# A change to a kernel

A Trainium2 kernel in raw Bass. Each change is traced through the code before it is run; then its result is given, and at the end why.

## The inputs

From the reference program:

~~~python
kernel_name = 'mk_conv_preact_d1_conv_nchw384_r2_6287c4'
_drawn_inputs = setup_inputs
def setup_inputs(seed: int=0):
    np.random.seed(seed)
    _w = jnp.asarray
    def _rec_inputs():
        import jax
        import jax.numpy as jnp
        _gk = jax.random.key(seed)
        x = -0.0001538 + 1 * jax.random.normal(jax.random.fold_in(_gk, 1), (16, 192, 32, 32), jnp.float32)
        return x
    x = _rec_inputs()
    def _L0_conv_setup():
        import jax, jax.numpy as jnp
        import numpy as np
        DIM = 192
        DIM_HEAD = 32
        NUM_HEAD = DIM // DIM_HEAD
        SCALE = DIM_HEAD ** (-0.5)
        key = jax.random.key(seed)
        k1, k2, k3, k4 = jax.random.split(key, 4)
        x = jax.random.normal(k1, (16, DIM, 32, 32), dtype=jnp.float32)
        qkv_w = jax.random.normal(k2, (3 * DIM, DIM), dtype=jnp.float32) * DIM ** (-0.5)
        proj_w = jax.random.normal(k3, (DIM, DIM), dtype=jnp.float32) * DIM ** (-0.5)
        proj_b = jax.random.normal(k4, (DIM,), dtype=jnp.float32) * 0.01
        return {'x': x, 'qkv_w': qkv_w, 'proj_w': proj_w, 'proj_b': proj_b}
    _L0_conv_all = _L0_conv_setup()
    _L0_conv_in = {k: v for k, v in _L0_conv_all.items() if k in ('qkv_w', 'proj_w', 'proj_b')}
    del _L0_conv_all
    return {'x': x, 'L0_conv_qkv_w': _L0_conv_in['qkv_w'], 'L0_conv_proj_w': _L0_conv_in['proj_w'], 'L0_conv_proj_b': _L0_conv_in['proj_b']}
def setup_inputs(seed=0):
    import zlib
    import numpy as np
    out = dict(_drawn_inputs(seed))
    spreads = {}
    factors = {'L0_conv_proj_b': 6.007}
    for name, (base, spread) in spreads.items():
        noise = np.random.default_rng([zlib.crc32(name.encode()), seed]).standard_normal(out[name].shape)
        drawn = base * np.exp(spread * noise) if base else spread * noise
        out[name] = jnp.asarray(drawn.astype(out[name].dtype))
    for name, factor in factors.items():
        out[name] = (out[name] * factor).astype(out[name].dtype)
    return out
~~~

## The kernel

This version passes the check below. Parts that the changes do not touch are left out, as marked.

~~~python
from contextlib import ExitStack
from math import sqrt
import numpy as np
import concourse.bass as bass
from concourse import mybir
F32 = mybir.dt.float32
F16 = mybir.dt.float16
ALU = mybir.AluOpType
ACT = mybir.ActivationFunctionType
AX_X = mybir.AxisListType.X
BATCH = 16
C = 192
H = W = 32
N = H * W
HEADS = 6
D = C // HEADS
GROUPS = 32
GROUP = C // GROUPS
EPS = 1e-5
SCALE = D ** -0.5
P = 128
HALF = 512
HALVES = N // HALF
TILES = N // P
PAIRS = HEADS // 2
SLOTS = PAIRS * TILES
CB = C - P
SCORE_UNITS = 4
SCORE_BANKS = 3
MAX_BANKS = 3
MAX_UNITS = SCORE_UNITS * SLOTS // MAX_BANKS
RING = 4
PAIR_RING = 4
OM = C // 2
STACK = 3 * D
SHIFTED = STACK + 2
SHIFT = 2.0 ** 15
LIMIT = 8192.0
XHAT_MAX = sqrt(GROUP * N)
PROJ_LIMIT = 64.0
LEAD = 12
SHIFT_SLOTS = {5: 1, 13: 2, 21: 0}
STATS_AT = ((16, 1), (16, 3), (17, 1), (17, 3))
STATS_OUT_SLOT, STATS_IN_SLOT = 18, 20
AGGREGATE_AT = (22, 2)
RSTD_SLOT = 23
NORM_OUT_SLOT, NORM_IN_SLOT = 0, 1
XHAT_AT = ((3, 3), (4, 1), (5, 3), (6, 1), (6, 3), (7, 3), (9, 1), (9, 3))
XLO_SLOTS = (8, 10)
QK_FIRST_SLOTS = (12, 13, 14, 15, 16, 17)
QK_SECOND_SLOTS = (17, 19, 22)
V_SECOND_SLOTS = (14, 15, 18, 20)
V_SLOTS = (7, 8, 11, 14)
QK_SLOTS = (12, 15, 19)
QK_LATE_SLOTS = (3, 4, 6)
PROJ_SLOTS = (16, 17, 20, 22)
SUMS_SLOTS = {10: 0, 18: 1, 2: 2}
EXTRA_SLOTS = (*SHIFT_SLOTS, *V_SLOTS, *QK_SLOTS, *QK_LATE_SLOTS, *PROJ_SLOTS, *SUMS_SLOTS)
assert len(set(EXTRA_SLOTS)) == len(EXTRA_SLOTS)
STACK_SLOTS = {7: 0, 9: 1, 11: 2}
QK_READERS = ((0, 1), (0, 2), (1, 2))
LOAD_SLOT = 10
PAIR = 2
PAIRS_A_HEAD = TILES // PAIR
BIAS_AT = ((10, 1), (11, 3))
QUAD_AT = 1
ADDED = (2, 4, 8, 10)
READY = (2, 6, 8, 10)
HEADS_TAKEN = TILES
SUMS_SPREAD = TILES + 4
INVERTED = TILES + 5
INV_SPREAD = TILES + 6
INV_GATHERED = TILES + 7
DIVIDED = TILES + 10
MOVED = (23, 21, 21)
VALUES_UNIT, HEADS_UNIT = 2, 3
STATS = 4
GROUP_STEPS = 3
XHAT = 8
LO = 2
MOVE = 16
ATTN_MOVES = 4
STACK_MOVES = 6
class Step:
    def __init__(self, b, at, extras):
        self.b = b
        self.parity = at % 2
        self.attend = 0 <= at < BATCH
        self.follow = 0 <= at + 1 < BATCH
        self.project_in = 0 <= at + 2 < BATCH
        self.take_stats = 0 <= at + 3 < BATCH
        self.tail = 0 <= at - 1 < BATCH
        self.qk_slots = {-2: QK_FIRST_SLOTS, -1: QK_SECOND_SLOTS}.get(at, QK_SLOTS)
        self.v_slots = V_SECOND_SLOTS if at == -1 else V_SLOTS
        self.late = at >= 0 and self.follow
        self.extras = extras
    def extra(self, s):
        if s in SHIFT_SLOTS and (self.follow if SHIFT_SLOTS[s] == 0 else self.attend):
            return "shift", SHIFT_SLOTS[s]
        if self.follow and s in self.v_slots:
            return "v", self.v_slots.index(s)
        if self.project_in and s in self.qk_slots:
            return "qk", self.qk_slots.index(s)
        if self.late and s in QK_LATE_SLOTS:
            return "qk", len(QK_SLOTS) + QK_LATE_SLOTS.index(s)
        if self.tail and s in PROJ_SLOTS:
            return "proj", PROJ_SLOTS.index(s)
        if s in SUMS_SLOTS and (self.tail if SUMS_SLOTS[s] == PAIRS - 1 else self.attend):
            return "sums", SUMS_SLOTS[s]
        return None
    def maxed(self, s):
        if s < SLOTS - LEAD:
            return (self.b, self.parity, s + LEAD) if self.attend else None
        return (self.b + 1, 1 - self.parity, s + LEAD - SLOTS) if self.follow else None
    def shifted(self, pair):
        return (self.b + 1, 1 - self.parity) if pair == 0 else (self.b, self.parity)
    def summed(self, pair):
        return self.b - 1 if pair == PAIRS - 1 else self.b
    def made(self, i):
        return (self.b + 2, self.parity) if i < len(self.qk_slots) else (self.b + 1, 1 - self.parity)
    def ordinal(self, slot):
        return self.extras + sum(self.extra(s) is not None for s in range(slot))
    def due(self, s, offset, every):
        at = s - offset
        if at % every == 0 and at >= 0 and self.attend:
            return [(self.b, self.parity, at // every)]
        if at % every == 0 and -SLOTS <= at < 0 and self.tail:
            return [(self.b - 1, 1 - self.parity, (at + SLOTS) // every)]
        return []
    def moved(self, s):
        return [x for p in range(PAIRS) for x in self.due(s, MOVED[p], TILES) if x[2] == p]
SPREAD = 4 * HALF // P
SETUP = 19
def run_steps(step):
    extras = 0
    for at in range(-3, BATCH + 1):
        st = Step(at, at, extras)
        step(st)
        extras = st.ordinal(SLOTS)
def due(count):
    return count > 0
def group_norm_attention(nc, x, qkv_wT, proj_wT, proj_b, identity, out):
    with ExitStack() as ctx:
        def sb(name, shape, dt):
            return ctx.enter_context(nc.sbuf_tensor(name, shape, dt))
        def psum(name, shape):
            return ctx.enter_context(nc.psum_tensor(name, shape, F32))
        def sem(name):
            return ctx.enter_context(nc.semaphore(name))
        scores_ps = psum("scores_ps", [P, SCORE_BANKS, HALF])
        max_ps = psum("max_ps", [P, MAX_BANKS, HALF])
        extra_ps = psum("extra_ps", [P, HALF])
        heads_ps = psum("heads_ps", [P, HALF])
# ... lines 154 to 158 left out
        xhat_a_hi = sb("xhat_a_hi", [P, 2, N], F16)
        xhat_a_lo = sb("xhat_a_lo", [P, 2, N], F16)
        xhat_b = sb("xhat_b", [P, 2, N], F16)
        xhat = sb("xhat", [P, 2, N], F32)
        x_sb = sb("x_sb", [P, 2, N], F32)
        qk_hi = sb("qk_hi", [P, 3, N], F16)
        qk_lo = sb("qk_lo", [P, 3, N], F16)
        heads_sb = sb("heads_sb", [P, 2, HALF], F32)
# ... lines 167 to 169 left out
        inv_rows = nc.dram_tensor("inv_rows", (4, HALF), F32, kind="Internal").ap()
# ... lines 171 to 182 left out
        w_hi = sb("w_hi", [P, 2, 3 * C], F16)
        w_lo = sb("w_lo", [P, 2, 3 * C], F16)
        wp_hi = sb("wp_hi", [P, 2, C], F16)
        wp_lo = sb("wp_lo", [P, 2, C], F16)
        bias = sb("bias", [OM, 2], F32)
# ... lines 188 to 194 left out
        half_stats = sb("half_stats", [P, 2, HALVES, 6], F32)
        stats_rows = nc.dram_tensor("stats_rows", (C, 6 * HALVES), F32, kind="Internal").ap()
        group_stats = sb("group_stats", [GROUPS, GROUP * 6 * HALVES], F32)
        group_mv = sb("group_mv", [GROUPS, 2], F32)
        var_eps = sb("var_eps", [GROUPS, 1], F32)
        neg_mu = sb("neg_mu", [GROUPS, 1], F32)
        minus_half = sb("minus_half", [GROUPS, 1], F32)
        group_norm = sb("group_norm", [GROUPS, 2], F32)
        norm_rows = nc.dram_tensor("norm_rows", (C, 2), F32, kind="Internal").ap()
        chan_norm = sb("chan_norm", [P, 2, 2], F32)
        half_max = sb("half_max", [P, 2, TILES, HALVES], F32)
        neg_max = sb("neg_max", [P, 2 * TILES], F32)
        shift_rows = sb("shift_rows", [2 * TILES, 2, P], F16)
        const_loaded = sem("const_loaded")
        setup = sem("setup")
        l1_ready = sem("l1_ready")
        shift_set = sem("shift_set")
        x_loaded = sem("x_loaded")
        stats_step = sem("stats_step")
        stats_out = sem("stats_out")
        stats_in = sem("stats_in")
        stats_seen = sem("stats_seen")
        group_step = sem("group_step")
        rstd_step = sem("rstd_step")
        norm_out = sem("norm_out")
        norm_in = sem("norm_in")
        xhat_ready = sem("xhat_ready")
# ... lines 222 to 226 left out
        qk_hi_ready = sem("qk_hi_ready")
# ... lines 228 to 244 left out
        attn_moved = sem("attn_moved")
        res_loaded = sem("res_loaded")
        y_stored = sem("y_stored")
        block = ctx.enter_context(nc.Block())
        @block.sync
        def _(sp):
            def load_x(j):
                sp.dma_start(x_sb[:, 0, :], x[j, 0:P, :]).then_inc(x_loaded, MOVE)
                for r in range(2):
                    sp.dma_start(x_sb[CB * r:CB * (r + 1), 1, :], x[j, P:C, :]).then_inc(x_loaded, MOVE)
            load_x(0)
            sp.dma_start(w_f32[:, 0, :], qkv_wT[0:P, :]).then_inc(const_loaded, MOVE)
            for r in range(2):
# ... lines 258 to 260 left out
                sp.dma_start(wp_f32[CB * r:CB * (r + 1), 1, :], proj_wT[P:C, :]).then_inc(const_loaded, MOVE)
            sp.dma_start(bias[:, :], proj_b).then_inc(const_loaded, MOVE)
            sp.dma_start(ident[:, :], identity).then_inc(const_loaded, MOVE)
            sp.sem_inc(y_stored, MOVE)
            def stack_pair(par, p):
                for stack, row, parts in ((q_stack, 2 * D * p, (qk_hi, qk_lo, qk_hi)),
                                          (k_stack, C + 2 * D * p, (qk_hi, qk_hi, qk_lo))):
                    for n, part in enumerate(parts):
                        sp.dma_start(stack[D * n:D * (n + 1), par, 2 * p:2 * p + 2, :],
                                     part[row % P:row % P + 2 * D, row // P, :]).then_inc(stacked[p], MOVE)
            def step(st):
                b = st.b
                for s in range(SLOTS):
                    if st.project_in and s == NORM_OUT_SLOT:
                        sp.wait_ge(rstd_step, 2 * (b + 3))
                        sp.dma_start(norm_rows[:, :].rearrange("(g c) k -> g c k", c=GROUP),
                                     group_norm[:, :].unsqueeze(1).broadcast_to([GROUPS, GROUP, 2])
                                     ).then_inc(norm_out, MOVE)
                    if st.project_in and s == NORM_IN_SLOT:
                        sp.wait_ge(norm_out, MOVE * (b + 3))
                        sp.dma_start(chan_norm[:, 0, :], norm_rows[0:P, :]).then_inc(norm_in, MOVE)
                        for r in range(2):
                            sp.dma_start(chan_norm[CB * r:CB * (r + 1), 1, :],
                                         norm_rows[P:C, :]).then_inc(norm_in, MOVE)
                    if st.take_stats and s == STATS_OUT_SLOT:
                        sp.wait_ge(stats_step, STATS * (b + 4))
                        for t, rows in enumerate((P, CB)):
                            sp.dma_start(stats_rows[P * t:P * t + rows, :],
                                         half_stats[0:rows, t, :, :].rearrange("p a b -> p (a b)")
                                         ).then_inc(stats_out, MOVE)
                    if st.take_stats and s == STATS_IN_SLOT:
                        sp.wait_ge(stats_out, 2 * MOVE * (b + 4))
                        sp.dma_start(group_stats[:, :],
                                     stats_rows[:, :].rearrange("(g c) k -> g (c k)", c=GROUP)
                                     ).then_inc(stats_in, MOVE)
                    if s == QK_FIRST_SLOTS[-1] + 1 and not st.follow and st.project_in:
                        sp.wait_ge(extra_freed, st.ordinal(s))
                        for p in range(PAIRS):
                            stack_pair(st.parity, p)
                    if s in STACK_SLOTS and st.late:
                        sp.wait_ge(extra_freed, st.ordinal(QK_LATE_SLOTS[-1]) + 1)
                        stack_pair(1 - st.parity, STACK_SLOTS[s])
# ... lines 303 to 336 left out
                        sp.wait_ge(y_stored, MOVE * b)
                        sp.dma_start(x_res[:, :, :],
                                     x[b - 1, :, :].rearrange("(t p) n -> p t n", p=OM)).then_inc(res_loaded, MOVE)
                    if s == LOAD_SLOT and st.project_in and b + 3 < BATCH:
                        sp.wait_ge(xhat_ready, XHAT * (b + 3))
                        load_x(b + 3)
                    if s == SLOTS - 1 and st.tail:
                        sp.wait_ge(extra_freed, st.ordinal(PROJ_SLOTS[-1]) + 1)
                        sp.dma_start(out[b - 1, :, :].rearrange("(t p) n -> p t n", p=OM),
# ... lines 346 to 349 left out
        def _(pe):
# ... lines 351 to 357 left out
            def row_max(st, s, u):
                j, par, s = st.maxed(s)
                p, tile = divmod(s, TILES)
                a, half = divmod(u, 2)
                h = 2 * p + a
                turn, bank = divmod(SCORE_UNITS * s + u, MAX_BANKS)
                g = MAX_UNITS * j + turn
                if tile == 0 and u == 0:
                    pe.wait_ge(stacked[p], MOVE * STACK_MOVES * (j + 1))
                if due(g):
                    pe.wait_ge(max_read[bank], g)
                pe.matmul(max_ps[:, bank, :], q_stack[0:STACK, par, h, P * tile:P * (tile + 1)],
                          k_stack[0:STACK, par, h, HALF * half:HALF * (half + 1)],
                          start=True, stop=True).then_inc(max_filled[bank], 1)
            def fill(st, s, part):
                kind, i = st.extra(s)
                g = st.ordinal(s)
                if part == 0 and due(g):
                    pe.wait_ge(extra_freed, g)
                last = None
                if kind == "shift" and part == 0:
                    pe.wait_ge(neg_max_ready, PAIRS * st.shifted(i)[0] + i + 1)
                    last = pe.transpose(extra_ps[0:2 * TILES, 0:P], neg_max[:, :], ident[:, :])
                elif kind == "qk":
                    t, half = divmod(i, 2)
                    j, par = st.made(i)
                    if i == 0 and part == 0:
                        pe.wait_ge(xlo_ready, LO * (j + 1))
                    o, n = slice(P * t, P * (t + 1)), slice(HALF * half, HALF * (half + 1))
                    last = product(part, extra_ps[:, :], w_hi[:, :, o], w_lo[:, :, o], xhat_a_hi[:, par, n],
                                   xhat_a_lo[:, par, n], xhat_b[:, par, n])
                elif kind == "v":
                    par, o = 1 - st.parity, slice(2 * C, 3 * C)
# ... lines 391 to 416 left out
            def product(part, to, hi, lo, a_hi, a_lo, b):
                if part == 0:
                    pe.matmul(to, hi[:, 0, :], a_hi, start=True, stop=False)
                    pe.matmul(to, lo[:, 0, :], a_hi, start=False, stop=False)
                    pe.matmul(to, hi[:, 0, :], a_lo, start=False, stop=False)
                    return None
                pe.matmul(to, hi[:, 1, :], b, start=False, stop=False)
                return pe.matmul(to, lo[:, 1, :], b, start=False, stop=True)
# ... lines 425 to 451 left out
            def step(st):
                for s in range(SLOTS):
                    for u in range(SCORE_UNITS):
                        if st.attend:
                            score(st, s, u)
                        if u == VALUES_UNIT:
                            if s == 0 and st.tail:
                                weigh(st.b - 1, 1 - st.parity, SLOTS - 1)
                            elif s > 0 and st.attend:
                                weigh(st.b, st.parity, s - 1)
                        if u >= 2 and st.extra(s) is not None:
                            fill(st, s, u - 2)
                        if st.maxed(s) is not None:
                            row_max(st, s, u)
            run_steps(step)
        @block.scalar
        def _(act):
            def take(st, s):
# ... lines 470 to 473 left out
                if kind == "qk":
                    t, half = divmod(i, 2)
                    if half == 0 and due(st.made(i)[0]):
                        for p in QK_READERS[t]:
                            act.wait_ge(stacked[p], MOVE * STACK_MOVES * st.made(i)[0])
                    nc.scalar.copy(qk_hi[:, t, HALF * half:HALF * (half + 1)],
                                   extra_ps[:, :]).then_inc(qk_hi_ready, 1)
                elif kind == "v":
                    nc.scalar.copy(v_sb[:, 1 - st.parity, 2 * i:2 * i + 2, :].rearrange("p t c -> p (t c)"),
                                   extra_ps[:, 0:2 * C]).then_inc(extra_freed, 1)
# ... lines 484 to 488 left out
            def add_bias(st, t):
                if t == 0:
                    act.wait_ge(res_loaded, MOVE * st.b)
                nc.scalar.activation(x_res[:, t, :], x_res[:, t, :], ACT.Identity,
                                     bias=bias[:, t:t + 1]).then_inc(res_biased, 1)
            def split_heads(st, s):
                for j, par, p in st.due(s, DIVIDED + 1, TILES):
                    k = PAIRS * j + p
                    act.wait_ge(divided, k + 1)
                    if due(k):
                        act.wait_ge(attn_moved, MOVE * ATTN_MOVES * k)
                    nc.scalar.copy(heads_hi[:, :], heads_out[:, :]).then_inc(heads_hi_ready, 1)
            def normalise(st, k):
                t, hi, half = k // 4, k // 2 % 2, k % 2
                if k == 0:
                    act.wait_ge(norm_in, 3 * MOVE * (st.b + 3))
                    if due(st.b + 2):
                        act.wait_ge(xlo_ready, LO * (st.b + 2))
                n = slice(HALF * half, HALF * (half + 1))
                to = (xhat[:, t, n], (xhat_a_hi, xhat_b)[t][:, st.parity, n])[hi]
                nc.scalar.activation(to, x_sb[:, t, n], ACT.Identity, bias=chan_norm[:, t, 1:2],
                                     scale=chan_norm[:, t, 0:1]).then_inc(xhat_ready, 1)
            def copy_heads(st, s):
                for j, par, p in st.due(s, HEADS_TAKEN, TILES):
                    k = PAIRS * j + p
                    act.wait_ge(heads_done, TILES * (k + 1))
                    if due(k - 1):
                        act.wait_ge(divided, k - 1)
                    nc.scalar.copy(heads_sb[:, (par + p) % 2, :], heads_ps[:, :]).then_inc(heads_taken, 1)
            def between(st, s, u):
                if u == 1:
                    split_heads(st, s)
                if st.project_in and (s, u) in XHAT_AT:
                    normalise(st, XHAT_AT.index((s, u)))
                if u == HEADS_UNIT:
                    copy_heads(st, s)
                if st.tail and (s, u) in BIAS_AT:
                    add_bias(st, BIAS_AT.index((s, u)))
            def step(st):
                for s in range(SLOTS):
                    take(st, s)
                    if st.attend:
                        for u in range(SCORE_UNITS):
                            a, half = divmod(u, 2)
                            g = SCORE_UNITS * (SLOTS * st.b + s) + u
                            if u == 0 and due(SLOTS * st.b + s - RING + 1):
                                act.wait_ge(heads_done, SLOTS * st.b + s - RING + 1)
                                was, q = divmod((s - RING) // PAIR, PAIRS_A_HEAD)
                                act.wait_ge(pairs_added, ADDED[-1] * (PAIRS * st.b + was) + ADDED[q])
                            act.wait_ge(scores_ready, g + 1)
                            nc.scalar.activation(probs[:, a, s % RING, HALF * half:HALF * (half + 1)],
                                                 scores_ps[:, u_bank(s, u), :], ACT.Exp,
                                                 scale=exp_scale[:, 0:1]).then_inc(probs_ready, 1)
                            between(st, s, u)
                    else:
                        for u in range(SCORE_UNITS):
                            between(st, s, u)
            run_steps(step)
        @block.gpsimd
        def _(pool):
            nc.gpsimd.memset(k_stack[STACK:SHIFTED, :, :, :], SHIFT).then_inc(shift_set, 1)
            def step(st):
                for s in range(SLOTS):
                    if st.project_in and s == XLO_SLOTS[0]:
                        pool.wait_ge(xhat_ready, XHAT * (st.b + 2) + XHAT // 2)
                        nc.gpsimd.tensor_tensor(xhat_a_lo[:, st.parity, :], xhat[:, 0, :],
                                                xhat_a_hi[:, st.parity, :], ALU.subtract).then_inc(xlo_ready, 1)
                    if st.project_in and s == XLO_SLOTS[1]:
                        pool.wait_ge(xhat_ready, XHAT * (st.b + 3))
                        if st.attend:
                            was, q = divmod(s // PAIR - 1, PAIRS_A_HEAD)
                            pool.wait_ge(pairs_added, READY[-1] * (PAIRS * st.b + was) + READY[q])
                        else:
                            pool.wait_ge(xlo_ready, 2 * (st.b + 2) + 1)
                        nc.gpsimd.tensor_tensor(xhat_b[CB:P, st.parity, :], xhat[CB:P, 1, :],
                                                xhat_b[CB:P, st.parity, :], ALU.subtract).then_inc(xlo_ready, 1)
                        pool.wait_ge(xlo_ready, 2 * (st.b + 3))
                    for j, par, p in st.due(s, DIVIDED, TILES):
                        k = PAIRS * j + p
                        pool.wait_ge(inv_broadcast, MOVE * (k + 1))
                        if due(k):
                            pool.wait_ge(heads_lo_ready, k)
                        nc.gpsimd.tensor_tensor(heads_out[:, :], heads_sb[:, (par + p) % 2, :], inv_sb[:, :],
                                                ALU.mult).then_inc(divided, 1)
                    for j, par, p in st.due(s, DIVIDED + 2, TILES):
                        k = PAIRS * j + p
                        pool.wait_ge(heads_hi_ready, k + 1)
                        nc.gpsimd.tensor_tensor(heads_lo[:, :], heads_out[:, :], heads_hi[:, :],
                                                ALU.subtract).then_inc(heads_lo_ready, 1)
                    if st.attend and s % PAIR == 1:
                        p, q = divmod(s // PAIR, PAIRS_A_HEAD)
                        k = PAIRS * st.b + p
                        for a in range(2):
                            pool.wait_ge(probs_ready, SCORE_UNITS * (SLOTS * st.b + s) + 2 * (a + 1))
                            if a == 0 and q == QUAD_AT and due(k):
                                pool.wait_ge(extra_filled, st.ordinal(s - 1) + 1)
                            nc.gpsimd.tensor_tensor(prob_pairs[:, a, q, :],
                                                    probs[:, a, (s - 1) % RING, :],
                                                    probs[:, a, s % RING, :], ALU.add).then_inc(pairs_added, 1)
                        if q == QUAD_AT:
                            for a in range(2):
                                pool.wait_ge(pairs_added, ADDED[-1] * k + ADDED[q] + a - 1)
                                nc.gpsimd.tensor_tensor(prob_pairs[:, a, q, :], prob_pairs[:, a, q, :],
                                                        prob_pairs[:, a, q - 1, :],
                                                        ALU.add).then_inc(pairs_added, 1)
                    if st.take_stats and s == RSTD_SLOT:
                        pool.wait_ge(group_step, GROUP_STEPS * (st.b + 4))
                        if due(st.b + 3):
                            pool.wait_ge(norm_out, MOVE * (st.b + 3))
                        nc.gpsimd.tensor_tensor(group_norm[:, 0:1], var_eps[:, :], minus_half[:, :],
                                                ALU.pow).then_inc(rstd_step, 1)
                        pool.wait_ge(rstd_step, 2 * (st.b + 3) + 1)
                        nc.gpsimd.tensor_tensor(group_norm[:, 1:2], neg_mu[:, :], group_norm[:, 0:1],
                                                ALU.mult).then_inc(rstd_step, 1)
            run_steps(step)
        @block.vector
        def _(dve):
            def half_statistics(b, n):
                t, half = divmod(n, 2)
                if n == 0:
                    dve.wait_ge(x_loaded, MOVE * 3 * (b + 4))
                    if due(b + 3):
                        dve.wait_ge(stats_out, 2 * MOVE * (b + 3))
                nc.vector.bn_stats(half_stats[:, t, half, :],
                                   x_sb[:, t, HALF * half:HALF * (half + 1)]).then_inc(stats_step, 1)
            def statistics(b):
                dve.wait_ge(stats_in, MOVE * (b + 4))
                if due(b + 3):
                    dve.wait_ge(rstd_step, 2 * (b + 3))
                dve.sem_inc(stats_seen, 1)
                nc.vector.bn_aggr(group_mv[:, :], group_stats[:, :]).then_inc(group_step, 1)
                dve.wait_ge(group_step, GROUP_STEPS * (b + 3) + 1)
                nc.vector.tensor_scalar(var_eps[:, :], group_mv[:, 1:2], EPS, None,
                                        ALU.add).then_inc(group_step, 1)
                nc.vector.tensor_scalar(neg_mu[:, :], group_mv[:, 0:1], -1.0, None,
                                        ALU.mult).then_inc(group_step, 1)
            nc.vector.memset(minus_half[:, :], -0.5)
            nc.vector.memset(ones[:, :], 1.0).then_inc(setup, 1)
            for n in range(2 * HALVES):
                half_statistics(-3, n)
            dve.wait_ge(const_loaded, MOVE * 8)
            for t in range(2):
                for w, absolute in ((w_f32, w_abs), (wp_f32, wp_abs)):
                    nc.vector.scalar_tensor_tensor(out=absolute[:, t, :], in0=w[:, t, :], scalar=-1.0,
                                                   in1=w[:, t, :], op0=ALU.mult,
                                                   op1=ALU.max).then_inc(setup, 1)
            statistics(-3)
            dve.wait_ge(l1_ready, 1)
            nc.vector.tensor_reduce(l1_max[:, 0:2], scores_ps[:, 0:2, 0:C], AX_X, ALU.max).then_inc(setup, 1)
            nc.vector.tensor_reduce(l1_max[:, 2:3], max_ps[:, 0, 0:C], AX_X, ALU.max).then_inc(setup, 1)
# ... lines 639 to 660 left out
            nc.vector.tensor_tensor(w_lo[:, :, :], w_f32[:, :, :], w_hi[:, :, :], ALU.subtract).then_inc(setup, 1)
            nc.vector.tensor_tensor(wp_lo[:, :, :], wp_f32[:, :, :], wp_hi[:, :, :],
                                    ALU.subtract).then_inc(setup, 1)
            def row_max(st, s, u):
                j, par, s = st.maxed(s)
                p, tile = divmod(s, TILES)
                a, half = divmod(u, 2)
                k = PAIRS * j + p
                turn, bank = divmod(SCORE_UNITS * s + u, MAX_BANKS)
                dve.wait_ge(max_filled[bank], MAX_UNITS * j + turn + 1)
                if tile == 0 and u == 0 and due(k):
                    dve.wait_ge(neg_max_ready, k)
                nc.vector.tensor_reduce(half_max[:, a, tile, half:half + 1], max_ps[:, bank, :], AX_X,
                                        ALU.max).then_inc(max_read[bank], 1)
            def read(st, s):
# ... lines 676 to 700 left out
                elif kind == "qk":
                    t, half = divmod(i, 2)
                    n = slice(HALF * half, HALF * (half + 1))
                    dve.wait_ge(qk_hi_ready, 6 * st.made(i)[0] + i + 1)
                    nc.vector.tensor_tensor(qk_lo[:, t, n], extra_ps[:, :], qk_hi[:, t, n],
                                            ALU.subtract).then_inc(extra_freed, 1)
            def step(st):
                for s in range(SLOTS):
                    for u in range(SCORE_UNITS):
                        if u == 0 and s > 0 and st.extra(s - 1) is not None:
                            read(st, s - 1)
                        if st.take_stats and st.project_in and (s, u) in STATS_AT:
                            half_statistics(st.b, STATS_AT.index((s, u)))
                        if st.take_stats and st.project_in and (s, u) == AGGREGATE_AT:
                            statistics(st.b)
                        if st.maxed(s) is not None:
                            row_max(st, s, u)
                    for j, par, p in st.due(s, INVERTED, TILES):
                        k = PAIRS * j + p
                        dve.wait_ge(sums_spread_out, MOVE * (k + 1))
                        if due(k):
                            dve.wait_ge(inv_gathered, MOVE * k)
                        nc.vector.reciprocal(inv_spread[:, :], sums_spread[:, :]).then_inc(inverted, 1)
                    if st.maxed(s) is not None and st.maxed(s)[2] % TILES == TILES - 1:
                        j, par, at = st.maxed(s)
                        for bank in range(MAX_BANKS):
                            dve.wait_ge(max_read[bank], MAX_UNITS * j
                                        + (SCORE_UNITS * (at + 1) - bank + MAX_BANKS - 1) // MAX_BANKS)
                        nc.vector.tensor_reduce(neg_max[:, :],
                                                half_max[:, :, :, :].rearrange("p a t h -> p (a t) h"),
                                                AX_X, ALU.max, negate=True).then_inc(neg_max_ready, 1)
            run_steps(step)
def u_bank(s, u):
    return (SCORE_UNITS * s + u) % SCORE_BANKS
def kernel(x, L0_conv_qkv_w, L0_conv_proj_w, L0_conv_proj_b):
# ... lines 736 to 747 left out
    ins = [nc.dram_tensor(name, a.shape, mybir.dt.from_np(a.dtype), kind="ExternalInput").ap()
           for name, a in arrays.items()]
    out = nc.dram_tensor("out", (BATCH, C, N), F32, kind="ExternalOutput").ap()
# ... lines 751 to 754 left out
~~~

## The check

Each version is built for the chip and then run in the instruction-level simulator with its race detector on. The run must end, and the outputs must be finite and agree with the reference within bounds. A version can fail by a data race, a semaphore race, a deadlock, NaN or inf, wrong values, a read of memory that it has not written, or a refusal by the build. The simulator fills memory that was never written with NaN and refuses most reads of bytes that still belong to an earlier tile.

## Change 1, to the kernel above

~~~diff
--- before.py
+++ after.py
@@ -40,7 +40,7 @@
 PROJ_LIMIT = 64.0
 LEAD = 12
 SHIFT_SLOTS = {5: 1, 13: 2, 21: 0}
-STATS_AT = ((16, 1), (16, 3), (17, 1), (17, 3))
+STATS_AT = ((8, 1), (9, 1), (10, 1), (11, 1))
 STATS_OUT_SLOT, STATS_IN_SLOT = 18, 20
 AGGREGATE_AT = (22, 2)
 RSTD_SLOT = 23
@@ -48,8 +48,16 @@
 XHAT_AT = ((3, 3), (4, 1), (5, 3), (6, 1), (6, 3), (7, 3), (9, 1), (9, 3))
 XLO_SLOTS = (8, 10)
 QK_FIRST_SLOTS = (12, 13, 14, 15, 16, 17)
-QK_SECOND_SLOTS = (17, 19, 22)
-V_SECOND_SLOTS = (14, 15, 18, 20)
+QK_SECOND_SLOTS = (19, 21, 22)
+V_SECOND_SLOTS = (10, 13, 14, 15)
+SHIFT_FIRST_SLOTS = {20: 0}
+SHIFT_LAST_SLOTS = {4: 1, 12: 2}
+XHAT_SECOND_AT = ((16, 1), (16, 3), (17, 1), (17, 3), (18, 1), (18, 3), (19, 1), (19, 3))
+XLO_SECOND_SLOTS = (18, 20)
+RSTD_SECOND_SLOT = 11
+STACK_FIRST_SLOTS = {16: 0, 18: 1, 20: 2}
+NORM_SECOND_SLOTS = (17, 19)
+LOAD_SECOND_SLOT = 23
 V_SLOTS = (7, 8, 11, 14)
 QK_SLOTS = (12, 15, 19)
 QK_LATE_SLOTS = (3, 4, 6)
@@ -88,15 +96,20 @@
         self.attend = 0 <= at < BATCH
         self.follow = 0 <= at + 1 < BATCH
         self.project_in = 0 <= at + 2 < BATCH
-        self.take_stats = 0 <= at + 3 < BATCH
+        self.take_stats = -1 <= at < BATCH - 3
+        self.first, self.second = at == -2, at == -1
         self.tail = 0 <= at - 1 < BATCH
         self.qk_slots = {-2: QK_FIRST_SLOTS, -1: QK_SECOND_SLOTS}.get(at, QK_SLOTS)
         self.v_slots = V_SECOND_SLOTS if at == -1 else V_SLOTS
         self.late = at >= 0 and self.follow
+        self.shift_slots = {-1: SHIFT_FIRST_SLOTS, BATCH - 1: SHIFT_LAST_SLOTS}.get(at, SHIFT_SLOTS)
+        self.xhat_at = XHAT_SECOND_AT if self.second else XHAT_AT
+        self.xlo_slots = XLO_SECOND_SLOTS if self.second else XLO_SLOTS
+        self.load_slot = LOAD_SECOND_SLOT if self.second else LOAD_SLOT
         self.extras = extras
     def extra(self, s):
-        if s in SHIFT_SLOTS and (self.follow if SHIFT_SLOTS[s] == 0 else self.attend):
-            return "shift", SHIFT_SLOTS[s]
+        if s in self.shift_slots and (self.follow if self.shift_slots[s] == 0 else self.attend):
+            return "shift", self.shift_slots[s]
         if self.follow and s in self.v_slots:
             return "v", self.v_slots.index(s)
         if self.project_in and s in self.qk_slots:
@@ -160,7 +173,7 @@
         xhat_a_lo = sb("xhat_a_lo", [P, 2, N], F16)
         xhat_b = sb("xhat_b", [P, 2, N], F16)
         xhat = sb("xhat", [P, 2, N], F32)
-        x_sb = sb("x_sb", [P, 2, N], F32)
+        x_sb = sb("x_sb", [P, 2, 2, N], F32)
         qk_hi = sb("qk_hi", [P, 3, N], F16)
         qk_lo = sb("qk_lo", [P, 3, N], F16)
         heads_sb = sb("heads_sb", [P, 2, HALF], F32)
@@ -201,7 +214,7 @@
         minus_half = sb("minus_half", [GROUPS, 1], F32)
         group_norm = sb("group_norm", [GROUPS, 2], F32)
         norm_rows = nc.dram_tensor("norm_rows", (C, 2), F32, kind="Internal").ap()
-        chan_norm = sb("chan_norm", [P, 2, 2], F32)
+        chan_norm = sb("chan_norm", [P, 2, 2, 2], F32)
         half_max = sb("half_max", [P, 2, TILES, HALVES], F32)
         neg_max = sb("neg_max", [P, 2 * TILES], F32)
         shift_rows = sb("shift_rows", [2 * TILES, 2, P], F16)
@@ -245,13 +258,17 @@
         attn_moved = sem("attn_moved")
         res_loaded = sem("res_loaded")
         y_stored = sem("y_stored")
+        def qk_bank(st, i):
+            if not st.first or i == 0:
+                return extra_ps[:, :]
+            return heads_ps[:, :] if i == 1 else (scores_ps[:, i - 2, :] if i < 5 else max_ps[:, 0, :])
         block = ctx.enter_context(nc.Block())
         @block.sync
         def _(sp):
             def load_x(j):
-                sp.dma_start(x_sb[:, 0, :], x[j, 0:P, :]).then_inc(x_loaded, MOVE)
+                sp.dma_start(x_sb[:, j % 2, 0, :], x[j, 0:P, :]).then_inc(x_loaded, MOVE)
                 for r in range(2):
-                    sp.dma_start(x_sb[CB * r:CB * (r + 1), 1, :], x[j, P:C, :]).then_inc(x_loaded, MOVE)
+                    sp.dma_start(x_sb[CB * r:CB * (r + 1), j % 2, 1, :], x[j, P:C, :]).then_inc(x_loaded, MOVE)
             load_x(0)
             sp.dma_start(w_f32[:, 0, :], qkv_wT[0:P, :]).then_inc(const_loaded, MOVE)
             for r in range(2):
@@ -261,6 +278,43 @@
                 sp.dma_start(wp_f32[CB * r:CB * (r + 1), 1, :], proj_wT[P:C, :]).then_inc(const_loaded, MOVE)
             sp.dma_start(bias[:, :], proj_b).then_inc(const_loaded, MOVE)
             sp.dma_start(ident[:, :], identity).then_inc(const_loaded, MOVE)
+            load_x(1)
+            def write_stats(j):
+                sp.wait_ge(stats_step, STATS * (j + 1))
+                if due(j):
+                    sp.wait_ge(stats_in, MOVE * j)
+                for t, rows in enumerate((P, CB)):
+                    sp.dma_start(stats_rows[P * t:P * t + rows, :],
+                                 half_stats[0:rows, t, :, :].rearrange("p a b -> p (a b)")
+                                 ).then_inc(stats_out, MOVE)
+            def read_stats(j):
+                sp.wait_ge(stats_out, 2 * MOVE * (j + 1))
+                if due(j):
+                    sp.wait_ge(group_step, GROUP_STEPS * j)
+                sp.dma_start(group_stats[:, :],
+                             stats_rows[:, :].rearrange("(g c) k -> g (c k)", c=GROUP)
+                             ).then_inc(stats_in, MOVE)
+            def write_norm(j):
+                sp.wait_ge(rstd_step, 2 * (j + 1))
+                if due(j):
+                    sp.wait_ge(norm_in, 3 * MOVE * j)
+                sp.dma_start(norm_rows[:, :].rearrange("(g c) k -> g c k", c=GROUP),
+                             group_norm[:, :].unsqueeze(1).broadcast_to([GROUPS, GROUP, 2])
+                             ).then_inc(norm_out, MOVE)
+            def read_norm(j):
+                sp.wait_ge(norm_out, MOVE * (j + 1))
+                if due(j - 1):
+                    sp.wait_ge(xhat_ready, XHAT * (j - 1))
+                sp.dma_start(chan_norm[:, j % 2, 0, :], norm_rows[0:P, :]).then_inc(norm_in, MOVE)
+                for r in range(2):
+                    sp.dma_start(chan_norm[CB * r:CB * (r + 1), j % 2, 1, :],
+                                 norm_rows[P:C, :]).then_inc(norm_in, MOVE)
+            write_stats(0)
+            read_stats(0)
+            write_norm(0)
+            write_stats(1)
+            read_norm(0)
+            read_stats(1)
             sp.sem_inc(y_stored, MOVE)
             def stack_pair(par, p):
                 for stack, row, parts in ((q_stack, 2 * D * p, (qk_hi, qk_lo, qk_hi)),
@@ -271,32 +325,21 @@
             def step(st):
                 b = st.b
                 for s in range(SLOTS):
-                    if st.project_in and s == NORM_OUT_SLOT:
-                        sp.wait_ge(rstd_step, 2 * (b + 3))
-                        sp.dma_start(norm_rows[:, :].rearrange("(g c) k -> g c k", c=GROUP),
-                                     group_norm[:, :].unsqueeze(1).broadcast_to([GROUPS, GROUP, 2])
-                                     ).then_inc(norm_out, MOVE)
-                    if st.project_in and s == NORM_IN_SLOT:
-                        sp.wait_ge(norm_out, MOVE * (b + 3))
-                        sp.dma_start(chan_norm[:, 0, :], norm_rows[0:P, :]).then_inc(norm_in, MOVE)
-                        for r in range(2):
-                            sp.dma_start(chan_norm[CB * r:CB * (r + 1), 1, :],
-                                         norm_rows[P:C, :]).then_inc(norm_in, MOVE)
+                    if st.project_in and st.attend and s == NORM_OUT_SLOT:
+                        write_norm(b + 2)
+                    if st.project_in and st.attend and s == NORM_IN_SLOT:
+                        read_norm(b + 2)
                     if st.take_stats and s == STATS_OUT_SLOT:
-                        sp.wait_ge(stats_step, STATS * (b + 4))
-                        for t, rows in enumerate((P, CB)):
-                            sp.dma_start(stats_rows[P * t:P * t + rows, :],
-                                         half_stats[0:rows, t, :, :].rearrange("p a b -> p (a b)")
-                                         ).then_inc(stats_out, MOVE)
+                        write_stats(b + 3)
                     if st.take_stats and s == STATS_IN_SLOT:
-                        sp.wait_ge(stats_out, 2 * MOVE * (b + 4))
-                        sp.dma_start(group_stats[:, :],
-                                     stats_rows[:, :].rearrange("(g c) k -> g (c k)", c=GROUP)
-                                     ).then_inc(stats_in, MOVE)
-                    if s == QK_FIRST_SLOTS[-1] + 1 and not st.follow and st.project_in:
+                        read_stats(b + 3)
+                    if st.first and s in STACK_FIRST_SLOTS:
                         sp.wait_ge(extra_freed, st.ordinal(s))
-                        for p in range(PAIRS):
-                            stack_pair(st.parity, p)
+                        stack_pair(st.parity, STACK_FIRST_SLOTS[s])
+                    if st.first and s == NORM_SECOND_SLOTS[0]:
+                        write_norm(1)
+                    if st.first and s == NORM_SECOND_SLOTS[1]:
+                        read_norm(1)
                     if s in STACK_SLOTS and st.late:
                         sp.wait_ge(extra_freed, st.ordinal(QK_LATE_SLOTS[-1]) + 1)
                         stack_pair(1 - st.parity, STACK_SLOTS[s])
@@ -337,9 +380,9 @@
                         sp.wait_ge(y_stored, MOVE * b)
                         sp.dma_start(x_res[:, :, :],
                                      x[b - 1, :, :].rearrange("(t p) n -> p t n", p=OM)).then_inc(res_loaded, MOVE)
-                    if s == LOAD_SLOT and st.project_in and b + 3 < BATCH:
+                    if s == st.load_slot and -2 <= b < BATCH - 4:
                         sp.wait_ge(xhat_ready, XHAT * (b + 3))
-                        load_x(b + 3)
+                        load_x(b + 4)
                     if s == SLOTS - 1 and st.tail:
                         sp.wait_ge(extra_freed, st.ordinal(PROJ_SLOTS[-1]) + 1)
                         sp.dma_start(out[b - 1, :, :].rearrange("(t p) n -> p t n", p=OM),
@@ -372,7 +415,7 @@
             def fill(st, s, part):
                 kind, i = st.extra(s)
                 g = st.ordinal(s)
-                if part == 0 and due(g):
+                if part == 0 and due(g) and not st.first:
                     pe.wait_ge(extra_freed, g)
                 last = None
                 if kind == "shift" and part == 0:
@@ -384,7 +427,7 @@
                     if i == 0 and part == 0:
                         pe.wait_ge(xlo_ready, LO * (j + 1))
                     o, n = slice(P * t, P * (t + 1)), slice(HALF * half, HALF * (half + 1))
-                    last = product(part, extra_ps[:, :], w_hi[:, :, o], w_lo[:, :, o], xhat_a_hi[:, par, n],
+                    last = product(part, qk_bank(st, i), w_hi[:, :, o], w_lo[:, :, o], xhat_a_hi[:, par, n],
                                    xhat_a_lo[:, par, n], xhat_b[:, par, n])
                 elif kind == "v":
                     par, o = 1 - st.parity, slice(2 * C, 3 * C)
@@ -477,7 +520,7 @@
                         for p in QK_READERS[t]:
                             act.wait_ge(stacked[p], MOVE * STACK_MOVES * st.made(i)[0])
                     nc.scalar.copy(qk_hi[:, t, HALF * half:HALF * (half + 1)],
-                                   extra_ps[:, :]).then_inc(qk_hi_ready, 1)
+                                   qk_bank(st, i)).then_inc(qk_hi_ready, 1)
                 elif kind == "v":
                     nc.scalar.copy(v_sb[:, 1 - st.parity, 2 * i:2 * i + 2, :].rearrange("p t c -> p (t c)"),
                                    extra_ps[:, 0:2 * C]).then_inc(extra_freed, 1)
@@ -506,8 +549,8 @@
                         act.wait_ge(xlo_ready, LO * (st.b + 2))
                 n = slice(HALF * half, HALF * (half + 1))
                 to = (xhat[:, t, n], (xhat_a_hi, xhat_b)[t][:, st.parity, n])[hi]
-                nc.scalar.activation(to, x_sb[:, t, n], ACT.Identity, bias=chan_norm[:, t, 1:2],
-                                     scale=chan_norm[:, t, 0:1]).then_inc(xhat_ready, 1)
+                nc.scalar.activation(to, x_sb[:, st.parity, t, n], ACT.Identity, bias=chan_norm[:, st.parity, t, 1:2],
+                                     scale=chan_norm[:, st.parity, t, 0:1]).then_inc(xhat_ready, 1)
             def copy_heads(st, s):
                 for j, par, p in st.due(s, HEADS_TAKEN, TILES):
                     k = PAIRS * j + p
@@ -518,8 +561,8 @@
             def between(st, s, u):
                 if u == 1:
                     split_heads(st, s)
-                if st.project_in and (s, u) in XHAT_AT:
-                    normalise(st, XHAT_AT.index((s, u)))
+                if st.project_in and (s, u) in st.xhat_at:
+                    normalise(st, st.xhat_at.index((s, u)))
                 if u == HEADS_UNIT:
                     copy_heads(st, s)
                 if st.tail and (s, u) in BIAS_AT:
@@ -547,13 +590,22 @@
         @block.gpsimd
         def _(pool):
             nc.gpsimd.memset(k_stack[STACK:SHIFTED, :, :, :], SHIFT).then_inc(shift_set, 1)
+            def scale_rows(j):
+                pool.wait_ge(group_step, GROUP_STEPS * (j + 1))
+                if due(j):
+                    pool.wait_ge(norm_out, MOVE * j)
+                nc.gpsimd.tensor_tensor(group_norm[:, 0:1], var_eps[:, :], minus_half[:, :],
+                                        ALU.pow).then_inc(rstd_step, 1)
+                pool.wait_ge(rstd_step, 2 * j + 1)
+                nc.gpsimd.tensor_tensor(group_norm[:, 1:2], neg_mu[:, :], group_norm[:, 0:1],
+                                        ALU.mult).then_inc(rstd_step, 1)
             def step(st):
                 for s in range(SLOTS):
-                    if st.project_in and s == XLO_SLOTS[0]:
+                    if st.project_in and s == st.xlo_slots[0]:
                         pool.wait_ge(xhat_ready, XHAT * (st.b + 2) + XHAT // 2)
                         nc.gpsimd.tensor_tensor(xhat_a_lo[:, st.parity, :], xhat[:, 0, :],
                                                 xhat_a_hi[:, st.parity, :], ALU.subtract).then_inc(xlo_ready, 1)
-                    if st.project_in and s == XLO_SLOTS[1]:
+                    if st.project_in and s == st.xlo_slots[1]:
                         pool.wait_ge(xhat_ready, XHAT * (st.b + 3))
                         if st.attend:
                             was, q = divmod(s // PAIR - 1, PAIRS_A_HEAD)
@@ -591,33 +643,29 @@
                                 nc.gpsimd.tensor_tensor(prob_pairs[:, a, q, :], prob_pairs[:, a, q, :],
                                                         prob_pairs[:, a, q - 1, :],
                                                         ALU.add).then_inc(pairs_added, 1)
+                    if st.first and s == RSTD_SECOND_SLOT:
+                        scale_rows(1)
                     if st.take_stats and s == RSTD_SLOT:
-                        pool.wait_ge(group_step, GROUP_STEPS * (st.b + 4))
-                        if due(st.b + 3):
-                            pool.wait_ge(norm_out, MOVE * (st.b + 3))
-                        nc.gpsimd.tensor_tensor(group_norm[:, 0:1], var_eps[:, :], minus_half[:, :],
-                                                ALU.pow).then_inc(rstd_step, 1)
-                        pool.wait_ge(rstd_step, 2 * (st.b + 3) + 1)
-                        nc.gpsimd.tensor_tensor(group_norm[:, 1:2], neg_mu[:, :], group_norm[:, 0:1],
-                                                ALU.mult).then_inc(rstd_step, 1)
+                        scale_rows(st.b + 3)
+            scale_rows(0)
             run_steps(step)
         @block.vector
         def _(dve):
-            def half_statistics(b, n):
+            def half_statistics(j, n):
                 t, half = divmod(n, 2)
                 if n == 0:
-                    dve.wait_ge(x_loaded, MOVE * 3 * (b + 4))
-                    if due(b + 3):
-                        dve.wait_ge(stats_out, 2 * MOVE * (b + 3))
+                    dve.wait_ge(x_loaded, MOVE * 3 * (j + 1))
+                    if due(j):
+                        dve.wait_ge(stats_out, 2 * MOVE * j)
                 nc.vector.bn_stats(half_stats[:, t, half, :],
-                                   x_sb[:, t, HALF * half:HALF * (half + 1)]).then_inc(stats_step, 1)
-            def statistics(b):
-                dve.wait_ge(stats_in, MOVE * (b + 4))
-                if due(b + 3):
-                    dve.wait_ge(rstd_step, 2 * (b + 3))
+                                   x_sb[:, j % 2, t, HALF * half:HALF * (half + 1)]).then_inc(stats_step, 1)
+            def statistics(j):
+                dve.wait_ge(stats_in, MOVE * (j + 1))
+                if due(j):
+                    dve.wait_ge(rstd_step, 2 * j)
                 dve.sem_inc(stats_seen, 1)
                 nc.vector.bn_aggr(group_mv[:, :], group_stats[:, :]).then_inc(group_step, 1)
-                dve.wait_ge(group_step, GROUP_STEPS * (b + 3) + 1)
+                dve.wait_ge(group_step, GROUP_STEPS * j + 1)
                 nc.vector.tensor_scalar(var_eps[:, :], group_mv[:, 1:2], EPS, None,
                                         ALU.add).then_inc(group_step, 1)
                 nc.vector.tensor_scalar(neg_mu[:, :], group_mv[:, 0:1], -1.0, None,
@@ -625,14 +673,16 @@
             nc.vector.memset(minus_half[:, :], -0.5)
             nc.vector.memset(ones[:, :], 1.0).then_inc(setup, 1)
             for n in range(2 * HALVES):
-                half_statistics(-3, n)
+                half_statistics(0, n)
             dve.wait_ge(const_loaded, MOVE * 8)
             for t in range(2):
                 for w, absolute in ((w_f32, w_abs), (wp_f32, wp_abs)):
                     nc.vector.scalar_tensor_tensor(out=absolute[:, t, :], in0=w[:, t, :], scalar=-1.0,
                                                    in1=w[:, t, :], op0=ALU.mult,
                                                    op1=ALU.max).then_inc(setup, 1)
-            statistics(-3)
+            statistics(0)
+            for n in range(2 * HALVES):
+                half_statistics(1, n)
             dve.wait_ge(l1_ready, 1)
             nc.vector.tensor_reduce(l1_max[:, 0:2], scores_ps[:, 0:2, 0:C], AX_X, ALU.max).then_inc(setup, 1)
             nc.vector.tensor_reduce(l1_max[:, 2:3], max_ps[:, 0, 0:C], AX_X, ALU.max).then_inc(setup, 1)
@@ -661,6 +711,7 @@
             nc.vector.tensor_tensor(w_lo[:, :, :], w_f32[:, :, :], w_hi[:, :, :], ALU.subtract).then_inc(setup, 1)
             nc.vector.tensor_tensor(wp_lo[:, :, :], wp_f32[:, :, :], wp_hi[:, :, :],
                                     ALU.subtract).then_inc(setup, 1)
+            statistics(1)
             def row_max(st, s, u):
                 j, par, s = st.maxed(s)
                 p, tile = divmod(s, TILES)
@@ -702,17 +753,17 @@
                     t, half = divmod(i, 2)
                     n = slice(HALF * half, HALF * (half + 1))
                     dve.wait_ge(qk_hi_ready, 6 * st.made(i)[0] + i + 1)
-                    nc.vector.tensor_tensor(qk_lo[:, t, n], extra_ps[:, :], qk_hi[:, t, n],
+                    nc.vector.tensor_tensor(qk_lo[:, t, n], qk_bank(st, i), qk_hi[:, t, n],
                                             ALU.subtract).then_inc(extra_freed, 1)
             def step(st):
                 for s in range(SLOTS):
                     for u in range(SCORE_UNITS):
                         if u == 0 and s > 0 and st.extra(s - 1) is not None:
                             read(st, s - 1)
-                        if st.take_stats and st.project_in and (s, u) in STATS_AT:
-                            half_statistics(st.b, STATS_AT.index((s, u)))
-                        if st.take_stats and st.project_in and (s, u) == AGGREGATE_AT:
-                            statistics(st.b)
+                        if st.take_stats and (s, u) in STATS_AT:
+                            half_statistics(st.b + 3, STATS_AT.index((s, u)))
+                        if st.take_stats and (s, u) == AGGREGATE_AT:
+                            statistics(st.b + 3)
                         if st.maxed(s) is not None:
                             row_max(st, s, u)
                     for j, par, p in st.due(s, INVERTED, TILES):
~~~

### Trace

1. The hunks in order.
- Slot constants: `STATS_AT` goes to slots 8 to 11, `QK_SECOND_SLOTS`, `V_SECOND_SLOTS`, and new first, second and last tables.
- `Step`: `take_stats` is now at -1..12; `shift_slots`, `xhat_at`, `xlo_slots`, `load_slot` vary by step.
- `x_sb` becomes [P,2,2,N], `chan_norm` [P,2,2,2], indexed by batch parity.
- `qk_bank` spreads six products of step -2 over extra_ps, heads_ps, scores_ps 0-2, max_ps 0.
- SP: `load_x(1)` at setup on `x_loaded`; helpers for stats and norm on `stats_out`, `stats_in`, `norm_out`, `norm_in`; a prologue; staged stack_pair; loads of b+4.
- PE: no `extra_freed` wait in step -2; qk target by `qk_bank`.
- ACT and DVE qk reads by `qk_bank`; normalise by parity.
- Pool: `scale_rows(0)` before the steps, `scale_rows(1)` at slot 11 of step -2.
- DVE: `half_statistics(j, n)`, `statistics(j)`, batch 1 during setup.

2. Space. x_sb grows by 8 KiB per partition and chan_norm by 16 bytes. Some tensors are left out, so the total cannot be formed. The printed ones (x_sb 16, xhat 8, four f16 groups and heads_sb) leave no sign of a refusal.

3. Prologue cycle: can SP, DVE and Pool block each other? SP `write_stats(0)` waits stats_step 4, from DVE's four bn_stats. `read_stats(0)` waits stats_out 32. DVE `statistics(0)` waits stats_in 16 and brings group_step to 3. Pool `scale_rows(0)` waits 3 and brings rstd_step to 2. SP `write_norm(0)` then passes. `write_stats(1)` waits stats_step 8 and stats_in 16; DVE's batch 1 bn_stats wait x_loaded 96 and stats_out 32, both available. `read_norm(0)` waits norm_out 16; `read_stats(1)` waits stats_out 64 and group_step 3. DVE `statistics(1)` waits stats_in 32 and rstd_step 2. Every wait has an earlier source, so there is no cycle.

4. Loads at setup: which increments can meet the first wait on x_loaded? SP issues `load_x(0)`, three DMAs `.then_inc(x_loaded, MOVE)`, then eight constant DMAs, then `load_x(1)`, three more on the same semaphore. No SP wait stands between them; the first is `sp.wait_ge(stats_step, STATS * (j + 1))` in `write_stats(0)`, after `load_x(1)`. DVE's first wait is `dve.wait_ge(x_loaded, MOVE * 3 * (j + 1))`, that is 48 for j = 0. Six DMAs, worth 96 in all, may be in flight while 48 is awaited. The Trainium skill's page on DMA bandwidth and descriptors says completion is not FIFO per issuing engine, and that two in-flight DMAs on one semaphore let a wait pass on the later one's engine increments. The eight constant DMAs between increment const_loaded and order nothing here. So 48 can be made up of, say, 32 from load_x(0) and 16 from load_x(1), with `x_sb[:, 0, 1, :]` not landed when bn_stats reads it. Before the change load_x(1) came only after `sp.wait_ge(xhat_ready, XHAT * (b + 3))` with b = -2, which followed the 48 wait. That ordering is gone.

5. Does the same happen for later loads? load_x(2) at step -2 slot 10 follows SP's stats_step 8 wait, which follows DVE's wait for 96. load_x(3) at step -1 slot 23 follows `write_stats(2)` at slot 18, stats_step 12, hence x_loaded 144. load_x(4) at step 0 slot 10 waits xhat_ready 24, whose last ACT op at (9,3) needs score (9,3); PE issues that after row_max (9,2), which waits for DVE's max_read of (8,3), behind DVE's 192 wait at (8,1). A middle trip, b = 5, has the same shape; the last, b = 11, loads batch 15. Only the first pair overlaps.

6. Buffer reuse. load_x(2) overwrites x_sb parity 0 after xhat_ready 8, when batch 0 is normalised. load_x(3) takes parity 1 after xhat_ready 16. `read_norm(2)` waits xhat_ready 8 before overwriting chan_norm parity 0. ACT reads parity 0 at at = -2, 1 at at = -1, matching j % 2. These are ordered.

7. PSUM in step -2. Six products go to six distinct banks, so the missing extra_freed wait costs no overwriting among them. DVE reads each after `qk_hi_ready`, so ACT and DVE do not share a bank at once. The setup reads of scores_ps and max_ps 0 precede w_lo on DVE; the PE wait on setup is left out, though w_lo needs one. In step -1 the first fill is v at slot 10, waiting extra_freed 6, before the first row_max at slot 12 writes max_ps bank 0. That closes the bank reuse.

8. Stacking. Slot 16 waits ordinal(16) = 4, slots 12-15, giving t = 0 and 1; pair 0 reads q row 0 (t 0) and k row 192 (t 1). Slot 18 waits 6, and pairs 1 and 2 read t = 0, 1, 2. The rows are complete.

9. Slots of step -1: v 10, 13, 14, 15; qk 19, 21, 22; shift 20, all distinct. neg_max for pair 0 of batch 0 is produced at the end of slot 19 (19 + 12 - 24 = 7). Step 15: neg_max for pair 1 after slot 3, pair 2 after slot 11; shifts at 4 and 12, distinct from sums 2, 10, 18 and proj 16, 17, 20, 22. The SP code that sends shift rows is in left-out lines; whether it keys on `SHIFT_SLOTS` cannot be told.

10. Second-step xhat. Normalise at slots 16-19 waits norm_in 96 and xlo_ready 2. norm_in 96 comes from `read_norm(1)` at SP slot 19 of step -2, behind rstd_step 4 from Pool slot 11. Pool at slots 18 and 20 waits xhat_ready 12 and 16. PE qk at slot 19 waits xlo_ready 4, and ACT's path through slots 16-19 needs nothing from that fill except `take` of earlier extras, whose exact place in slot order is partly left out; the extra at 15 is the last before 19. No cycle shows.

11. Weighing. The fault of step 4 is met first, by DVE's very first wait, and exists structurally on every run: a wait at 48 with 96 worth of unordered increments. The stale read of x_sb behind it is a data race that depends on that same wait, so the semaphore race ranks first. The remaining doubt is whether the detector treats one queue's DMAs as ordered, and the left-out shift code. The forecast is a semaphore race on `x_loaded`.

Verdict before the run: it fails with a semaphore race (chance of passing: 22 in 100).

### Result

The version failed with a semaphore race.

~~~text
SemaphoreRace: SP (I-63) increments semaphore 104:x_loaded from 48 to 64 and is not ordered after DVE (I-18474)'s wait for it >= 48, which can be met by SP (I-52) (incremented it to 16), SP (I-53) (incremented it to 32), SP (I-54) (incremented it to 48) and also by SP (I-53) (incremented it to 32), SP (I-54) (incremented it to 48) and this update: on hardware the wait may pass after either.
~~~

## Trying a fix

Step 4 found this fault: SP I-52 to I-54 are `load_x(0)`, I-63 belongs to `load_x(1)`, and DVE I-18474 is the wait for 48. One `x_loaded` per parity separates them and keeps both loads in flight; waiting before `load_x(1)` would not.

~~~diff
--- before.py
+++ after.py
@@ -223,5 +223,5 @@
         l1_ready = sem("l1_ready")
         shift_set = sem("shift_set")
-        x_loaded = sem("x_loaded")
+        x_loaded = [sem(f"x_loaded_{r}") for r in range(2)]
         stats_step = sem("stats_step")
         stats_out = sem("stats_out")
@@ -267,7 +267,7 @@
         def _(sp):
             def load_x(j):
-                sp.dma_start(x_sb[:, j % 2, 0, :], x[j, 0:P, :]).then_inc(x_loaded, MOVE)
+                sp.dma_start(x_sb[:, j % 2, 0, :], x[j, 0:P, :]).then_inc(x_loaded[j % 2], MOVE)
                 for r in range(2):
-                    sp.dma_start(x_sb[CB * r:CB * (r + 1), j % 2, 1, :], x[j, P:C, :]).then_inc(x_loaded, MOVE)
+                    sp.dma_start(x_sb[CB * r:CB * (r + 1), j % 2, 1, :], x[j, P:C, :]).then_inc(x_loaded[j % 2], MOVE)
             load_x(0)
             sp.dma_start(w_f32[:, 0, :], qkv_wT[0:P, :]).then_inc(const_loaded, MOVE)
@@ -655,5 +655,5 @@
                 t, half = divmod(n, 2)
                 if n == 0:
-                    dve.wait_ge(x_loaded, MOVE * 3 * (j + 1))
+                    dve.wait_ge(x_loaded[j % 2], MOVE * 3 * (j // 2 + 1))
                     if due(j):
                         dve.wait_ge(stats_out, 2 * MOVE * j)
~~~

Batches 0 and 1 each wait for 48 on their own semaphore. Batch j + 2 is loaded only after `xhat_ready` shows batch j normalised, hence after DVE's wait for batch j, so every count is unambiguous. The prologue's other semaphores recount cleanly. One more semaphore is needed. The risks are a left-out use of `x_loaded`, the left-out shift transfers with their moved slots, and the left-out start of `take`; they are unlikely but unchecked. Chance of passing: 77 in 100.

The patched version passed the check.

The run confirms that separate counts for the two parities remove the semaphore race in the simulator; the patched version was not run on a chip. The patch cures the fault: both loads stay in flight at setup, no order is added, and the cost is one semaphore. The printed lines show no second place to mend. The pass covers the left-out shift and `take` code only together with the rest, since no run tested those hunks alone.

## Why change 1 failed

The deciding rule is in the message and in the Trainium skill's DMA page: two DMAs in flight on one semaphore can fill each other's count, since up to 16 engines finish independently. Before the change, `load_x(1)` stood behind `sp.wait_ge(xhat_ready, XHAT * (b + 3))` with b = -2, so batch 0 was already normalised. A chip could take statistics from unlanded data; not run.

The trace in hindsight. The forecast of the failure was right. Step 4 decided it. Recounted, these hold: stats_step 8, stats_out 64 and group_step 3 in step 3; 144 and 192 in step 5; ordinal(16) = 4 in step 8; norm_in 96 and xlo_ready 4 in step 10. The result settles step 11's doubt about the detector: DMAs of one queue are not taken as completing in order. The patched version's pass, with the other hunks kept, also settles for the check the space doubt of step 2 and the shift rows of step 9. Steps 7, 9 and 10 leaned on left-out lines and said so.

To carry over. When a change prefetches a second buffer by DMA, check whether its increments share a semaphore with the first load while some wait counts only the first load. Sharing is safe if the second load's increments are ordered after that wait, or after the increments that the wait counts. If neither order holds, add one of them, or keep both loads in flight by giving each buffer its own semaphore and recounting the thresholds.
